# A change to a kernel

A Trainium2 kernel in raw Bass. Each change is traced through the code before it is run; then its result is given, and at the end why.

## The inputs

The reference program's inputs, by name, type and shape:

~~~text
L0_attn_x: float32 [16, 512, 128]
L0_attn_sf_w: float32 [128, 128]
L0_attn_sf_b: float32 [128]
L0_attn_mask: float32 [128, 128]
L0_attn_wq: float32 [128, 128]
L0_attn_bq: float32 [128]
L0_attn_wk: float32 [128, 128]
L0_attn_bk: float32 [128]
L0_attn_wv: float32 [128, 128]
L0_attn_bv: float32 [128]
L0_attn_wo: float32 [128, 128]
L0_attn_bo: float32 [128]
L0_attn_ff1_w: float32 [512, 128]
L0_attn_ff1_b: float32 [512]
L0_attn_ff2_w: float32 [128, 512]
L0_attn_ff2_b: float32 [128]
L0_attn_g1: float32 [128]
L0_attn_b1: float32 [128]
L0_attn_g2: float32 [128]
L0_attn_b2: float32 [128]
L0_attn_g3: float32 [128]
L0_attn_b3: float32 [128]
L0_ffn_wg: float32 [32, 128]
L0_ffn_w1: float32 [32, 128, 128]
L0_ffn_w2: float32 [32, 128, 128]
L0_ffn_w3: float32 [32, 128, 128]
L0_ffn_sw1: float32 [128, 128]
L0_ffn_sw2: float32 [128, 128]
L0_ffn_sw3: float32 [128, 128]
~~~

## The kernel

This version passes the check below. Parts that the changes do not touch are left out, as marked.

~~~python
from contextlib import ExitStack
import concourse.bass as bass
from concourse import mybir
FP32 = mybir.dt.float32
BF16 = mybir.dt.bfloat16
I32 = mybir.dt.int32
U32 = mybir.dt.uint32
ALU = mybir.AluOpType
ACT = mybir.ActivationFunctionType
AX = mybir.AxisListType.X
P = 128
NB, SEQ, D = 16, 512, 128
TILES = SEQ // P
NH, DH = 16, 8
FFC = 4
NE, TOPK, GROUPS, TOPG = 32, 4, 8, 4
GE = NE // GROUPS
NTOK = NB * SEQ
CAP = int(1.25 * NTOK * TOPK / NE)
CT = CAP // P
W_AT, ID_AT = D, D + NE
ROW = D + NE + 1
SLOTS = 20
PARTS_Q = (0, 1, 2, 0, 1, 0)
PARTS_K = (0, 0, 0, 1, 1, 2)
NS = len(PARTS_Q)
LN_EPS, SUM_EPS = 1e-5, 1e-9
PE_AT = {"t1": -18, "sf": -15, "t2": -10, "q": -9, "k": -7, "v": -5, "pv": (3, 5, 6, 5), "by_token": 9, "ct": 27, "wo": 29, "t3": 35, "ff1": (36, 37, 37, 38), "ff2": (41, 41, 42, 42), "t4": 48, "logits": 52, "counts": 67}
ACT_AT = {"n1T": -18, "n2T": -10, "q_out": -9, "k_out": -7, "q_part2": -7, "k_part2": -6, "save": 6, "ctT": 28, "n3T": 35, "h1": (36, 37, 37, 38), "x2T": 48, "exp": 55}
DVE_AT = {"stats0": -23, "aggr0": -22, "norm0": -19, "x1": -15, "stats1": -14, "aggr1": -13, "norm1": -11, "v_out": -3, "den": 9, "rden": 10, "ctx": 11, "xm": 29, "stats2": 31, "aggr2": 32, "norm2": 34, "xf": 42, "stats3": 43, "aggr3": 45, "norm3": 47, "lg": 52, "group_max": 53, "group_top": 54, "group_idx": 55, "ex_sum": 56, "rz": 57, "group_eq": 56, "group_left": 57, "masked": 58, "top": 59, "top_idx": 60, "top_eq": 61, "sel": 64, "pos": 68, "weight_sum": 68, "over": 69, "rws": 70, "chosen": 71, "slots8": 72, "idx": 73}
POOL_AT = {"xsf": -23, "rstd0": -22, "rstd1": -12, "x1b": -8, "xfb": -8, "q_less1": -8, "k_less1": -6, "q_less2": -6, "k_less2": -5, "rstd2": 32, "xs": 31, "rstd3": 46, "exs": 54, "sw": 58, "wm": 67, "row": 71, "scatter": (73, 74, 74, 75, 77, 77, 78, 78, 78, 79, 80, 81, 82, 83, 84, 85)}
FAR = 65536.0
class Batch:
    def __init__(self, r, k, copies=2):
        self.r, self.k, self.copies = r, k, copies
        self.n = copies * r + k
        self.par = k % copies
        self.half = r + k // copies
    def shift(self, by):
        return Batch(self.r, self.k + by, self.copies)
    def live(self):
        return not isinstance(self.n, int) or 0 <= self.n < NB
def after(engine, semaphore, value):
    if isinstance(value, int) and value <= 0:
        return
    engine.wait_ge(semaphore, value)
def due(b, slot, at):
    sequence = b.shift(-(at // SLOTS))
    return sequence if at % SLOTS == slot and sequence.live() else None
def done_before(sequence, at, other):
    count = sequence.n - (other - at) // SLOTS
    return min(count, NB) if isinstance(count, int) else count
def run_sequences(engine, iteration):
    for b in range(-2, 6):
        iteration(Batch(0, b))
    with engine.Fori(3, NB // 2 - 1) as r:
        iteration(Batch(r, 0))
        iteration(Batch(r, 1))
    for b in range(NB - 2, NB + 4):
        iteration(Batch(0, b))
def build(nc, x, sfT, maskT, wqT, wkT, wvT, woT, ff1T, ff2T, sf_b, bq, bk, bv, bo, ff1_b, ff2_b,
# ... lines 62 to 64 left out
    slots = nc.dram_tensor("slots", [NE * CAP, ROW], FP32, kind="Internal").ap()
    slots_v = slots.rearrange("(e c p) r -> e p c r", p=P, c=CT)
    ysum = [nc.dram_tensor(f"ysum{i}", [NTOK + CAP, D], FP32, kind="Internal").ap() for i in range(2)]
    ysum_v = [y[0:NTOK, :].rearrange("(b t p) d -> b p t d", p=P, t=TILES) for y in ysum]
    z = nc.dram_tensor("z", [NTOK, D], FP32, kind="Internal").ap()
    z_v = z.rearrange("(b t p) d -> b p t d", p=P, t=TILES)
    xT = nc.dram_tensor("xT", [NB, D, SEQ], FP32, kind="Internal").ap()
    with ExitStack() as ctx:
        place = ctx
        def sb(name, shape, dt=FP32):
            return place.enter_context(nc.sbuf_tensor(name, shape, dt))
        def pair(name, shape, dt=FP32):
            return [sb(f"{name}_{i}", shape, dt) for i in range(2)]
        def sem(name):
            return ctx.enter_context(nc.semaphore(name))
        SFT, MASKT, SFW = sb("SFT", [P, D]), sb("MASKT", [P, D]), sb("SFW", [P, D])
        WQ, WK, WV, WO = sb("WQ", [P, D]), sb("WK", [P, D]), sb("WV", [P, D]), sb("WO", [P, D])
        FF1, FF2 = sb("FF1", [P, FFC * P]), sb("FF2", [P, FFC, D])
        WG = sb("WG", [P, NE])
        SW1, SW2, SW3 = sb("SW1", [P, D]), sb("SW2", [P, D]), sb("SW3", [P, D])
        SFB, BV, BO, FF2B = sb("SFB", [P, D]), sb("BV", [P, D]), sb("BO", [P, D]), sb("FF2B", [P, D])
        BQ, BK, BQS = sb("BQ", [P, 1]), sb("BK", [P, 1]), sb("BQS", [P, 1])
        G1, B1, G2, B2 = sb("G1", [P, 1]), sb("B1", [P, 1]), sb("G2", [P, 1]), sb("B2", [P, 1])
        G3, B3, FF1B = sb("G3", [P, 1]), sb("B3", [P, 1]), sb("FF1B", [P, FFC])
        IDENT = sb("IDENT", [P, P])
        CAUSAL = sb("CAUSAL", [P, 2 * P])
        EARLIER, ALLONE = sb("EARLIER", [P, P], BF16), sb("ALLONE", [P, P], BF16)
        NEGHALF, EPS, ZERO, STEP = (sb(n, [P, TILES]) for n in ("NEGHALF", "EPS", "ZERO", "STEP"))
        IOTA_I = sb("IOTA_I", [P, NE], I32)
        IOTA_E, SLOT0 = sb("IOTA_E", [P, NE]), sb("SLOT0", [P, NE])
        TOK_I, TOK = sb("TOK_I", [P, CT], I32), sb("TOK", [P, CT])
        FILL = sb("FILL", [P, CT, ROW])
        TICK, HOLD, POOL_HOLD = sb("TICK", [P, 1]), sb("HOLD", [P, 9]), sb("POOL_HOLD", [P, TILES])
        HOLDS = pair("HOLDS", [P, 1])
        seq_scope = ExitStack()
        place = seq_scope
        X, X1B, XFB = pair("X", [P, TILES, D]), pair("X1B", [P, TILES, D]), pair("XFB", [P, TILES, D])
        X1 = sb("X1", [P, TILES, D])
        XM = sb("XM", [P, TILES, D])
        XS = sb("XS", [P, TILES, D])
        NORM_C, NORM_D = sb("NORM_C", [P, TILES, D]), sb("NORM_D", [P, TILES, D])
        NORM = [NORM_C, NORM_C, NORM_D]
        NORMT_C, NORMT_D = sb("NORMT_C", [P, SEQ]), sb("NORMT_D", [P, SEQ])
        NORMT = [NORMT_C, NORMT_C, NORMT_D]
        STATS = [sb(f"STATS{i}", [P, TILES, 6]) for i in range(4)]
        MV = [sb(f"MV{i}", [P, TILES, 2]) for i in range(4)]
        VE = [sb(f"VE{i}", [P, TILES]) for i in range(4)]
        RSTD = [sb(f"RSTD{i}", [P, TILES]) for i in range(4)]
        QF, KF = sb("QF", [P, SEQ]), sb("KF", [P, SEQ])
        QP = [sb(f"QP{i}", [P, SEQ], BF16) for i in range(3)]
        KP = [sb(f"KP{i}", [P, SEQ], BF16) for i in range(3)]
        QS, KS = pair("QS", [P, NH, SEQ], BF16), pair("KS", [P, NH, SEQ], BF16)
        VONE = pair("VONE", [P, TILES, NH, DH + 1])
        ATT = pair("ATT", [P, 5, 2, 512])
        OSB = sb("OSB", [P, SEQ])
        DEN, RDEN = sb("DEN", [P, TILES, 4]), sb("RDEN", [P, TILES, 4])
        CTX, CTXT = sb("CTX", [P, TILES, D]), sb("CTXT", [P, SEQ])
        H1 = sb("H1", [P, FFC, SEQ])
        ROWS = pair("ROWS", [P, TILES, ROW])
        X2T = sb("X2T", [P, SEQ])
        LG, ML = sb("LG", [P, TILES, NE]), sb("ML", [P, TILES, NE])
        GM, GM8 = sb("GM", [P, TILES, GROUPS]), sb("GM8", [P, TILES, 8])
        GI, IX = sb("GI", [P, TILES, 8], U32), sb("IX", [P, TILES, 8], U32)
        RMAX, ZSUM, RZ = sb("RMAX", [P, TILES]), sb("ZSUM", [P, TILES]), sb("RZ", [P, TILES])
        NEG, LEFT = sb("NEG", [P, TILES * GROUPS, TOPG]), sb("LEFT", [P, TILES * GROUPS])
        M8 = sb("M8", [P, TILES, 8])
        EQE = sb("EQE", [P, TILES, NE, TOPK])
        SEL = sb("SEL", [P, TILES + 1, NE], BF16)
        EXS, EX, SW, WM = (sb(n, [P, TILES, NE]) for n in ("EXS", "EX", "SW", "WM"))
        WS, WSE, RWS = sb("WS", [P, TILES]), sb("WSE", [P, TILES]), sb("RWS", [P, TILES])
        POS, PB, OVER, PO, PV = (sb(n, [P, TILES, NE]) for n in ("POS", "PB", "OVER", "PO", "PV"))
        CARRY, TOTAL = sb("CARRY", [P, NE]), sb("TOTAL", [P, NE])
        D8 = sb("D8", [P, TILES, 8])
        IDX = pair("IDX", [P, TILES, TOPK], I32)
        SC = ctx.enter_context(nc.psum_tensor("SC", [P, 4, 512], FP32))
        O = ctx.enter_context(nc.psum_tensor("O", [P, 512], FP32))
        LA = ctx.enter_context(nc.psum_tensor("LA", [P, 512], FP32))
        LB = ctx.enter_context(nc.psum_tensor("LB", [P, 512], FP32))
        LC = ctx.enter_context(nc.psum_tensor("LC", [P, 512], FP32))
        const_in, filled = sem("const_in"), sem("filled")
# ... lines 145 to 149 left out
        tok_next = sem("tok_next")
        setup_pool, setup_dve, setup_act = sem("setup_pool"), sem("setup_dve"), sem("setup_act")
        second_zeroed = sem("second_zeroed")
        dve_slots = sem("dve_slots")
# ... lines 154 to 168 left out
        (x2_ready, t4_done, x2T_ready, logits_done, lg_ready, rmax_ready, exs_ready, ex_ready, rz_ready,
         sw_ready, sel_ready, wm_ready, counts_done, pos_ready, carry_ready, rws_ready, row_ready,
         idx_ready) = (sem(n) for n in (
            "x2_ready", "t4_done", "x2T_ready", "logits_done", "lg_ready", "rmax_ready", "exs_ready", "ex_ready",
            "rz_ready", "sw_ready", "sel_ready", "wm_ready", "counts_done", "pos_ready", "carry_ready",
            "rws_ready", "row_ready", "idx_ready"))
        consts = [(SFT[:, :], sfT), (MASKT[:, :], maskT), (WQ[:, :], wqT), (WK[:, :], wkT), (WV[:, :], wvT),
                  (WO[:, :], woT), (FF1[:, :], ff1T), (FF2[:, :, :], ff2T.rearrange("(c f) d -> f c d", f=P)),
                  (WG[:, :], wgT), (SW1[:, :], sw1), (SW2[:, :], sw2), (SW3[:, :], sw3),
                  (SFB[:, :], sf_b.partition_broadcast(P)), (BV[:, :], bv.partition_broadcast(P)),
                  (BO[:, :], bo.partition_broadcast(P)), (FF2B[:, :], ff2_b.partition_broadcast(P)),
                  (BQ[:, :], bq), (BK[:, :], bk), (G1[:, :], g1), (B1[:, :], b1), (G2[:, :], g2),
                  (B2[:, :], b2), (G3[:, :], g3), (B3[:, :], b3), (FF1B[:, :], ff1_b)]
        CONST_IN = 16 * len(consts)
        SETUP_POOL, SETUP_DVE = 16, 10
        WHOLE = NTOK // CAP
        FILLS = NE + WHOLE + 3
        STACKED = 16 * 2 * NS
        SENT = 16 * TILES * TOPK
        seq_block = seq_scope.enter_context(nc.Block())
        @seq_block.sync
        def _(sp):
            sp.dma_start(X[0][:, :, :], x_v[0]).then_inc(x_in[0], 16)
            for dst, src in consts[0::2]:
                sp.dma_start(dst, src).then_inc(const_in, 16)
            def iteration(b):
                c, e, nxt = b.shift(1), b.shift(-2), b.shift(2)
                if nxt.live() and not (isinstance(nxt.n, int) and nxt.n == 0):
                    after(sp, x_used, nxt.n - 1)
                    sp.dma_start(X[nxt.par][:, :, :], x_v[bass.ds(nxt.n, 1)].rearrange("o p t d -> (o p) t d")
                                 ).then_inc(x_in[nxt.par], 16)
                if e.live():
                    sp.wait_ge(x2_ready, e.n + 1)
                    sp.dma_start(ysum_v[0][bass.ds(e.n, 1)].rearrange("o p t d -> (o p) t d"),
                                 ROWS[e.par][:, :, 0:D]).then_inc(y_stored[e.par], 16)
                    sp.wait_ge(x2T_ready, e.n + 1)
                    sp.dma_start(xT[bass.ds(e.n, 1)].rearrange("o d t -> (o d) t"), X2T[:, :]).then_inc(xT_saved, 16)
                if c.live():
                    after(sp, sc_ready, SLOTS * (c.n - 1))
                    if isinstance(c.n, int) and c.n == 1:
                        sp.wait_ge(second_zeroed, 2)
                    for stack, parts, order, ready in (
                            (QS, QP, PARTS_Q, (q01_ready, q2_ready, q3_ready)),
                            (KS, KP, PARTS_K, (k01_ready, k2_ready, k3_ready))):
                        for part in range(3):
                            sp.wait_ge(ready[part], c.n + 1)
                            for at in range(NS):
                                if order[at] == part:
                                    sp.dma_start(
                                        stack[c.par][DH * at:DH * (at + 1), :, :],
                                        parts[part][:, :].rearrange_multi_partition(
                                            "(d h) t -> d h t", d=DH).to_physical()
                                    ).then_inc(stack_in[c.par], 16)
            run_sequences(sp, iteration)
        @seq_block.gpsimd
        def _(pool):
            nc.gpsimd.memset(IDENT[:, :], 0.0).then_inc(setup_pool, 1)
            nc.gpsimd.memset(CAUSAL[:, :], 1.0).then_inc(setup_pool, 1)
# ... lines 227 to 229 left out
            nc.gpsimd.memset(ZERO[:, :], 0.0).then_inc(setup_pool, 1)
            nc.gpsimd.memset(STEP[:, :], float(SEQ)).then_inc(setup_pool, 1)
            nc.gpsimd.iota(IOTA_I[:, :], pattern=[[1, NE]], base=0, channel_multiplier=0).then_inc(setup_pool, 1)
            nc.gpsimd.iota(TOK_I[:, :], pattern=[[P, CT]], base=0, channel_multiplier=1).then_inc(setup_pool, 1)
# ... lines 234 to 244 left out
            nc.gpsimd.tensor_scalar(SLOT0[:, :], IOTA_E[:, :], float(CAP), 1.0, ALU.mult, ALU.add
                                    ).then_inc(setup_pool, 1)
            nc.gpsimd.memset(KS[0][:, :, :], 0.0).then_inc(setup_pool, 1)
            pool.wait_ge(const_in, CONST_IN)
            last_slot = pool.to_reg(NE * CAP - 1)
            def rstd(i, b):
                pool.wait_ge(aggr_done[i], b.n + 1)
                nc.gpsimd.tensor_tensor(VE[i][:, :], MV[i][:, :, 1], EPS[:, :], ALU.add).then_inc(eps_added[i], 1)
                pool.wait_ge(eps_added[i], b.n + 1)
                nc.gpsimd.tensor_tensor(RSTD[i][:, :], VE[i][:, :], NEGHALF[:, :], ALU.pow
                                        ).then_inc(rstd_ready[i], 1)
            def row_bc(vec):
                return vec[:, :].unsqueeze(1).to_broadcast([P, TILES, D])
            def scatter(f, at):
                tile, k = divmod(at, TOPK)
                if at == 0:
# ... lines 261 to 270 left out
            def iteration(b):
                for s in range(SLOTS):
                    if isinstance(b.n, int) and b.n == -1 and s in (4, 14):
                        nc.gpsimd.memset((QS, KS)[s == 14][1][:, :, :], 0.0).then_inc(second_zeroed, 1)
                    if c := due(b, s, POOL_AT["xsf"]):
                        pool.wait_ge(x_in[c.par], 16 * (c.half + 1))
# ... lines 277 to 331 left out
                    if f := due(b, s, POOL_AT["row"]):
# ... lines 333 to 337 left out
                        nc.gpsimd.tensor_tensor(ROWS[f.par][:, :, ID_AT], TOK[:, 0:TILES], ZERO[:, :], ALU.add
                                                ).then_inc(row_ready, 1)
                    for at in range(TILES * TOPK):
                        if f := due(b, s, POOL_AT["scatter"][at]):
                            scatter(f, at)
            run_sequences(pool, iteration)
        @seq_block.vector
        def _(dve):
            ticks = [0]
            def base(b):
                return (b.n + 2) * SLOTS
            nc.vector.memset(FILL[:, :, :], 0.0).then_inc(setup_dve, 1)
            nc.vector.memset(ALLONE[:, :], 1.0).then_inc(setup_dve, 1)
            nc.vector.memset(SEL[:, :, :], 0.0).then_inc(setup_dve, 1)
            nc.vector.memset(CARRY[:, :], 0.0).then_inc(setup_dve, 1)
            nc.vector.memset(O[:, :], 0.0).then_inc(setup_dve, 1)
            nc.vector.memset(QS[0][:, :, :], 0.0).then_inc(setup_dve, 1)
            dve.wait_ge(setup_pool, SETUP_POOL)
            for i in range(2):
                nc.vector.memset(VONE[i][:, :, :, DH:DH + 1], 1.0).then_inc(setup_dve, 1)
            dve.wait_ge(setup_dve, 1)
            nc.vector.tensor_scalar(FILL[:, :, ID_AT], TOK[:, :], float(NTOK), None, ALU.add).then_inc(setup_dve, 1)
            dve.wait_ge(const_in, CONST_IN)
            nc.vector.tensor_tensor(SFW[:, :], SFT[:, :], MASKT[:, :], ALU.mult).then_inc(setup_dve, 1)
            def hold(place):
                nc.vector.memset(HOLD[:, place:place + 1], 0.0)
            def stats(i, src):
                for t in range(TILES):
                    last = nc.vector.bn_stats(STATS[i][:, t, :], src[:, t, :])
                return last
            def aggregate(i):
                hold(i)
                for t in range(TILES):
                    last = nc.vector.bn_aggr(MV[i][:, t, :], STATS[i][:, t, :])
                last.then_inc(aggr_done[i], 1)
            def normalise(i, dst, src, b):
                dve.wait_ge(rstd_ready[i], b.n + 1)
                for t in range(TILES):
                    last = nc.vector.tensor_scalar(dst[:, t, 0:D], src[:, t, :], MV[i][:, t, 0:1],
                                                   RSTD[i][:, t:t + 1], ALU.subtract, ALU.mult)
                return last
            def tiles(psum):
                return psum[:, :].rearrange("p (t d) -> p t d", t=TILES)
            def mask_group(b, s):
                hg, j = divmod(s, 5)
# ... lines 383 to 398 left out
            def context(b, hg, step):
                lc = LC[:, :].rearrange("p (t h r) -> p t h r", t=TILES, h=4)
                if step == 0:
                    dve.wait_ge(ot_done, 4 * b.n + hg + 1)
                    return nc.vector.tensor_scalar(DEN[:, :, :], lc[:, :, :, DH], SUM_EPS, None, ALU.add)
                if step == 1:
                    return nc.vector.reciprocal(RDEN[:, :, :], DEN[:, :, :])
                dst = CTX[:, :, 4 * DH * hg:4 * DH * (hg + 1)].rearrange("p t (h c) -> p t h c", h=4)
                if hg == 0:
                    after(dve, ct_done, b.n)
                nc.vector.tensor_tensor(dst, lc[:, :, :, 0:DH],
                                        RDEN[:, :, :].unsqueeze(3).to_broadcast([P, TILES, 4, DH]),
                                        ALU.mult).then_inc(ctx_ready, 1)
                return None
            def iteration(b):
                for s in range(SLOTS):
# ... lines 415 to 437 left out
                    if c := due(b, s, DVE_AT["v_out"]):
                        dve.wait_ge(v_done, c.n + 1)
                        after(dve, pv_done, 4 * (c.n - 1))
                        nc.vector.tensor_tensor(
                            VONE[c.par][:, :, :, 0:DH], LA[:, :].rearrange("p (t h c) -> p t h c", t=TILES, h=NH),
                            BV[:, :].rearrange("p (h c) -> p h c", h=NH).unsqueeze(1).to_broadcast(
                                [P, TILES, NH, DH]), ALU.add).then_inc(v_ready, 1)
                        last = None
                    for step, name in enumerate(("den", "rden", "ctx")):
# ... lines 447 to 576 left out
        def _(act):
            def rows_of(y, first, last):
                return y[first:last, :].rearrange("(c p) d -> p c d", p=P)
            fills = [(slots_v[i], FILL[:, :, :]) for i in range(NE)]
            fills += [(rows_of(ysum[1], i * CAP, (i + 1) * CAP), FILL[:, :, 0:D]) for i in range(WHOLE)]
            fills += [(rows_of(ysum[1], WHOLE * CAP, NTOK), FILL[:, 0:(NTOK - WHOLE * CAP) // P, 0:D])]
            fills += [(rows_of(y, NTOK, NTOK + CAP), FILL[:, :, 0:D]) for y in ysum]
            assert len(fills) == FILLS
            for dst, src in consts[1::2]:
                act.dma_start(dst, src).then_inc(const_in, 16)
            act.wait_ge(setup_dve, SETUP_DVE - 1)
            act.wait_ge(const_in, CONST_IN)
            nc.scalar.mul(BQS[:, :], BQ[:, :], DH ** -0.5).then_inc(setup_act, 1)
            def relu_group(b, s):
                hg, j = divmod(s, 5)
                act.wait_ge(relu_dve, SLOTS * b.n + s + 1)
                if j == 0:
                    after(act, pv_done, 4 * b.n + hg - 1)
                src = SC[:, 2 * (s % 2):2 * (s % 2) + 2, :]
                dst = ATT[hg % 2][:, j, :, :]
                if j < 4:
                    lo = P if j < 2 else 2 * P
                    src, dst = src[:, :, lo:512], dst[:, :, lo:512]
                else:
                    src = src.rearrange("p a (h q) -> p (a h) q", h=2)[:, :, P:2 * P]
                    dst = dst.rearrange("p a (h q) -> p (a h) q", h=2)[:, :, P:2 * P]
                nc.scalar.activation(dst, src, ACT.Relu).then_inc(relu_act, 1)
            def save_context(b, hg):
                act.wait_ge(pv_done, 4 * b.n + hg + 1)
                after(act, ot_done, 4 * b.n + hg)
                nc.scalar.copy(OSB[:, :], O[:, :]).then_inc(o_saved, 1)
            def iteration(b):
                for s in range(SLOTS):
                    if isinstance(b.n, int) and 2 <= s < 13 and 0 <= 11 * b.n + s - 2 < FILLS:
                        dst, src = fills[11 * b.n + s - 2]
                        act.dma_start(dst, src).then_inc(filled, 16)
                    if b.live():
                        relu_group(b, s)
# ... lines 615 to 617 left out
                    if c := due(b, s, ACT_AT["n1T"]):
                        act.wait_ge(t1_done, c.n + 1)
                        after(act, v_done, c.n)
                        nc.scalar.activation(NORMT[0][:, :], LA[:, :], ACT.Identity, bias=B1[:, :],
                                             scale=G1[:, :]).then_inc(n1T_ready, 1)
                    if c := due(b, s, ACT_AT["n2T"]):
                        act.wait_ge(t2_done, c.n + 1)
                        act.wait_ge(sf_done, c.n + 1)
                        nc.scalar.activation(NORMT[1][:, :], LA[:, :], ACT.Identity, bias=B2[:, :],
                                             scale=G2[:, :]).then_inc(n2T_ready, 1)
                    if c := due(b, s, ACT_AT["q_out"]):
                        act.wait_ge(q_done, c.n + 1)
# ... lines 630 to 635 left out
                        nc.scalar.activation(QP[0][:, :], LA[:, :], ACT.Identity, bias=BQS[:, :],
                                             scale=DH ** -0.5).then_inc(q01_ready, 1)
                    if c := due(b, s, ACT_AT["k_out"]):
                        act.wait_ge(k_done, c.n + 1)
# ... lines 640 to 676 left out
        def _(pe):
            pe.wait_ge(setup_dve, SETUP_DVE)
            pe.wait_ge(setup_pool, SETUP_POOL)
            pe.wait_ge(const_in, CONST_IN)
            LA_USERS = {"t1": (n1T_ready, 1, 1), "logits": (lg_ready, 1, 1), "sf": (x1_ready, 1, 1),
                        "t2": (n2T_ready, 1, 1), "q": (q01_ready, 1, 1), "k": (k01_ready, 1, 1),
                        "v": (v_ready, 1, 1), "counts": (pos_ready, 1, 1)}
            LB_USERS = {"ct": (ctT_ready, 1, 1), "wo": (xm_ready, 1, 1),
                        "t3": (n3T_ready, 1, 1), "ff2": (xf_ready, 1, 1)}
            LC_USERS = {"t4": (x2T_ready, 1, 1)}
# ... lines 687 to 689 left out
            def start_of(user):
                if user.startswith("by_token"):
                    return PE_AT["by_token"] + 5 * int(user[-1])
                at = PE_AT[user.split("_")[0]]
                return at[int(user[-1]) if user.startswith("ff1") else 0] if isinstance(at, tuple) else at
            def bank_read(users, user, sequence):
                start = start_of(user)
                others = sorted((name for name in users if name != user),
                                key=lambda name: (start - start_of(name)) % SLOTS)
                for name in others[:1] if not isinstance(sequence.n, int) else others:
                    semaphore, counts, which = users[name]
                    count = done_before(sequence, start, start_of(name))
                    if not isinstance(count, int) or count > 0:
                        pe.wait_ge(semaphore, counts * (count - 1) + which)
            def transposes(psum, src):
                for t in range(TILES):
                    last = nc.tensor.transpose(psum[:, t * P:(t + 1) * P], src(t), IDENT[:, :])
                return last
            def by_token(psum, srcT, weight, width):
                for t in range(TILES):
                    last = nc.tensor.matmul(psum[:, t * width:(t + 1) * width], srcT[:, t * P:(t + 1) * P],
                                            weight, start=True, stop=True)
                return last
            def scores(b, s):
                hg, j = divmod(s, 5)
                if s == 0:
                    pe.wait_ge(stack_in[b.par], STACKED * (b.half + 1))
                after(pe, relu_act, SLOTS * b.n + s - 1)
                q, k = QS[b.par], KS[b.par]
                bank = 2 * (s % 2)
                def block(head, at, col, key):
                    return nc.tensor.matmul(SC[:, at, col:col + SEQ - key * P], k[:, head, key * P:(key + 1) * P],
                                            q[:, head, key * P:SEQ], start=True, stop=True)
                for i in range(2):
                    head = 4 * hg + 2 * (j % 2) + i
                    if j < 2:
                        last = block(head, bank + i, 0, 0)
                    elif j < 4:
                        block(head, bank + i, 0, 3)
                        last = block(head, bank + i, P, 1)
                    else:
                        block(4 * hg + 2 * i, bank + i, 0, 2)
                        last = block(4 * hg + 2 * i + 1, bank + i, 2 * P, 2)
                last.then_inc(sc_ready, 1)
            def context(b, hg, key):
                pe.wait_ge(relu_act, SLOTS * b.n + 5 * hg + (2, 4, 5, 4)[key])
                if key == 0:
                    pe.wait_ge(v_ready, b.n + 1)
                    after(pe, o_saved, 4 * b.n + hg)
                a = ATT[hg % 2]
                for i in range(4):
                    if key == 0:
                        att = a[:, i // 2, i % 2, :]
                    elif key == 1:
                        att = a[:, 2 + i // 2, i % 2, P:512]
                    elif key == 2:
                        att = a[:, 4, i // 2, 2 * P * (i % 2):2 * P * (i % 2 + 1)]
                    else:
                        att = a[:, 2 + i // 2, i % 2, 0:P]
                    last = nc.tensor.matmul(O[32 * i:32 * i + DH + 1, key * P:SEQ], VONE[b.par][:, key, 4 * hg + i, :],
                                            att, start=key == 0, stop=key == 2)
                if key == 2:
                    last.then_inc(pv_done, 1)
            def context_by_token(b, hg):
                pe.wait_ge(o_saved, 4 * b.n + hg + 1)
                bank_read(LC_USERS, f"by_token_{hg}", b)
                transposes(LC, lambda t: OSB[:, t * P:(t + 1) * P]).then_inc(ot_done, 1)
            def iteration(b):
                for s in range(SLOTS):
                    if b.live():
                        scores(b, s)
                    for key in (0, 1, 3, 2):
                        for hg in range(4):
                            if q := due(b, s, PE_AT["pv"][key] + 5 * hg):
                                context(q, hg, key)
                    for hg in range(4):
                        if q := due(b, s, PE_AT["by_token"] + 5 * hg):
# ... lines 767 to 788 left out
                    if c := due(b, s, PE_AT["v"]):
                        bank_read(LA_USERS, "v", c)
                        by_token(LA, NORMT[1], WV[:, :], D).then_inc(v_done, 1)
                    if d := due(b, s, PE_AT["ct"]):
                        pe.wait_ge(ctx_ready, 4 * (d.n + 1))
# ... lines 794 to 803 left out
                    for i in range(FFC):
                        if d := due(b, s, PE_AT["ff1"][i]):
# ... lines 806 to 808 left out
                            nc.tensor.matmul((LB, LC)[i % 2][:, :], FF1[:, i * P:(i + 1) * P], NORMT[2][:, :],
                                             start=True, stop=True).then_inc(ff1_done, 1)
                    for t in range(TILES):
                        if d := due(b, s, PE_AT["ff2"][t]):
# ... lines 813 to 844 left out
        LIST = pair("LIST", [P, CT, ROW])
        WCOL = pair("WCOL", [P, CT])
        IDS = pair("IDS", [P, CT], I32)
        XE, SH, HT = pair("XE", [P, SEQ]), pair("SH", [P, SEQ]), pair("HT", [P, SEQ])
        XSH = sb("XSH", [P, SEQ])
        OUTB, ZB = pair("OUTB", [P, CT, D]), sb("ZB", [P, TILES, D])
# ... lines 851 to 856 left out
        PAIRS = NE // 2
        SHARED = 2
        CHUNKS = [(0, 0, 4), (0, 4, 4), (0, 8, 2), (SHARED, 0, 2), (1, 0, 4), (1, 4, 4), (1, 8, 2), (SHARED, 2, 2)]
        NCH = len(CHUNKS)
        OWN = [k for k, ch in enumerate(CHUNKS) if ch[0] != SHARED]
        LISTED, ADDED = 16 * 5, 16 * CT
        T_BANK, H1_BANK = [SC[:, 0, :], SC[:, 1, :]], [SC[:, 2, :], SC[:, 3, :]]
        H3_BANK, OUT_BANK = [LA[:, :], LB[:, :]], [LC[:, :], O[:, :]]
        block = experts_scope.enter_context(nc.Block())
        def run_pairs(engine, pair_of):
            pair_of(0, True, False)
            with engine.Fori(1, PAIRS - 1) as p:
                pair_of(p, False, False)
            pair_of(PAIRS - 1, False, True)
        @block.sync
        def _(sp):
            for i in range(2):
                sp.wait_ge(rows_sent[i], SENT * NB // 2)
                sp.wait_ge(y_stored[i], 16 * NB // 2)
            sp.wait_ge(xT_saved, 16 * NB)
            def store_z(p):
                sp.wait_ge(out_saved, (p + 1) * NCH)
                sp.dma_start(z_v[bass.ds(p, 1)].rearrange("o p t d -> (o p) t d"), ZB[:, :, :]).then_inc(z_stored, 16)
            def pair_of(p, first, last):
                for q in range(2):
                    e = p * 2 + q
                    after(sp, out_saved, (p - 1) * NCH + 4 * q + 3)
                    sp.dma_start(LIST[q][:, :, :], slots_v[bass.ds(e, 1)].rearrange("o p c r -> (o p) c r")
                                 ).then_inc(list_in[q], 16)
                    sp.dma_start(WCOL[q][:, :].unsqueeze(2),
                                 slots_v[bass.ds(e, 1), :, :, bass.ds(e + W_AT, 1)].rearrange(
                                     "o p c r -> (o p) c r"), allow_slow_non_contiguous=True).then_inc(list_in[q], 16)
                    for dst, src in ((W1, w1), (W3, w3), (W2, w2)):
                        sp.dma_start(dst[q][:, :], src[bass.ds(e, 1)].rearrange("o i j -> (o i) j")
                                     ).then_inc(list_in[q], 16)
                if not first:
                    store_z(p - 1)
                sp.dma_start(XSH[:, :], xT[bass.ds(p, 1)].rearrange("o d t -> (o d) t")).then_inc(xsh_in, 16)
                if last:
                    store_z(p)
            run_pairs(sp, pair_of)
        @block.gpsimd
        def _(pool):
            def pair_of(p, first, last):
                for q in range(2):
                    pool.wait_ge(ids_ready, p * 2 + q + 1)
                    if not first:
                        pool.wait_ge(added[q], p * ADDED)
                    for k, (who, tile0, n) in enumerate(CHUNKS):
                        if who != q:
                            continue
                        if k % 4 < 2:
                            pool.wait_ge(out_saved, p * NCH + k + 1 + k % 4)
                            after(pool, held, p * 4 + q * 2 + k % 4)
                            nc.gpsimd.tensor_tensor(POOL_HOLD[:, :], ZERO[:, :], ZERO[:, :], ALU.add).then_inc(held, 1)
                        for tile in range(tile0, tile0 + n):
                            pool.indirect_dma_start(
                                out=ysum[q][:, :],
                                out_offset=bass.IndirectOffsetOnAxis(ap=IDS[q][:, tile:tile + 1], axis=0),
                                in_=OUTB[q][:, tile, :], in_offset=None, compute_op=ALU.add,
                            ).then_inc(added[q], 16)
            run_pairs(pool, pair_of)
        @block.scalar
        def _(act):
            def evacuate(p, j):
                act.wait_ge(tr_done, p * len(OWN) + j + 1)
                n = CHUNKS[OWN[j]][2] * P
                back = (p * NCH + OWN[j - 2] + 1) if j >= 2 else (p - 1) * NCH + OWN[j - 2] + 1
                after(act, h_done, back)
                nc.scalar.copy(XE[j % 2][:, 0:n], T_BANK[j % 2][:, 0:n]).then_inc(xe_ready, 1)
            def pair_of(p, first, last):
                if first:
                    evacuate(p, 0)
                for k, (who, tile0, n) in enumerate(CHUNKS):
                    nxt = (k + 1) % NCH
                    if nxt in OWN and not (last and nxt == 0):
                        evacuate(p + (nxt == 0), OWN.index(nxt))
                    act.wait_ge(h_done, p * NCH + k + 1)
                    after(act, ht_ready, p * NCH + k - 1)
                    nc.scalar.activation(SH[k % 2][:, 0:n * P], H1_BANK[k % 2][:, 0:n * P], ACT.Silu
                                         ).then_inc(silu_done, 1)
            run_pairs(act, pair_of)
        @block.vector
        def _(dve):
            def save(p, k):
                who, tile0, n = CHUNKS[k]
                dve.wait_ge(ffn_done, p * NCH + k + 1)
                src = OUT_BANK[k % 2][:, 0:n * P].rearrange("p (t d) -> p t d", d=D)
                if who == SHARED:
                    if tile0 == 0:
                        after(dve, z_stored, p * 16)
                    nc.vector.tensor_copy(ZB[:, tile0:tile0 + n, :], src).then_inc(out_saved, 1)
                else:
                    if tile0 == 0:
                        after(dve, added[who], p * ADDED)
                    nc.vector.tensor_tensor(
                        OUTB[who][:, tile0:tile0 + n, :], src,
                        WCOL[who][:, tile0:tile0 + n].unsqueeze(2).to_broadcast([P, n, D]), ALU.mult
                    ).then_inc(out_saved, 1)
            def pair_of(p, first, last):
                for k, (who, tile0, n) in enumerate(CHUNKS):
                    if who != SHARED and tile0 == 0:
                        dve.wait_ge(list_in[who], (p + 1) * LISTED)
                        after(dve, added[who], p * ADDED)
                        nc.vector.tensor_copy(IDS[who][:, :], LIST[who][:, :, ID_AT]).then_inc(ids_ready, 1)
                    dve.wait_ge(silu_done, p * NCH + k + 1)
                    after(dve, ffn_done, p * NCH + k - 1)
                    nc.vector.tensor_tensor(HT[k % 2][:, 0:n * P], SH[k % 2][:, 0:n * P],
                                            H3_BANK[k % 2][:, 0:n * P], ALU.mult).then_inc(ht_ready, 1)
                    if k > 0:
                        save(p, k - 1)
                    elif not first:
                        save(p - 1, NCH - 1)
                if last:
                    save(p, NCH - 1)
            run_pairs(dve, pair_of)
        @block.tensor
        def _(pe):
            def transpose(p, j):
                who, tile0, n = CHUNKS[OWN[j]]
                if tile0 == 0:
                    pe.wait_ge(list_in[who], (p + 1) * LISTED)
                after(pe, xe_ready, p * len(OWN) + j - 1)
                for t in range(n):
                    last = nc.tensor.transpose(T_BANK[j % 2][:, t * P:(t + 1) * P], LIST[who][:, tile0 + t, 0:D],
                                               IDENT[:, :])
                last.then_inc(tr_done, 1)
            def up(p, k):
                who, tile0, n = CHUNKS[k]
                if who == SHARED:
                    pe.wait_ge(xsh_in, (p + 1) * 16)
                    moving, first_w, third_w = XSH[:, tile0 * P:(tile0 + n) * P], SW1, SW3
                else:
                    j = OWN.index(k)
                    pe.wait_ge(xe_ready, p * len(OWN) + j + 1)
                    moving, first_w, third_w = XE[j % 2][:, 0:n * P], W1[who], W3[who]
                after(pe, ht_ready, p * NCH + k - 1)
                nc.tensor.matmul(H1_BANK[k % 2][:, 0:n * P], first_w[:, :], moving, start=True, stop=True)
                nc.tensor.matmul(H3_BANK[k % 2][:, 0:n * P], third_w[:, :], moving, start=True, stop=True
                                 ).then_inc(h_done, 1)
            def down(p, k):
                who, tile0, n = CHUNKS[k]
                pe.wait_ge(ht_ready, p * NCH + k + 1)
                after(pe, out_saved, p * NCH + k - 1)
                for t in range(n):
                    last = nc.tensor.matmul(OUT_BANK[k % 2][:, t * P:(t + 1) * P], HT[k % 2][:, t * P:(t + 1) * P],
                                            (SW2 if who == SHARED else W2[who])[:, :], start=True, stop=True)
                last.then_inc(ffn_done, 1)
            def pair_of(p, first, last):
                if first:
                    transpose(p, 0)
                for k in range(NCH):
                    nxt = (k + 1) % NCH
                    if nxt in OWN and not (last and nxt == 0):
                        transpose(p + (nxt == 0), OWN.index(nxt))
                    up(p, k)
                    if k > 0:
                        down(p, k - 1)
                    elif not first:
                        down(p - 1, NCH - 1)
                if last:
                    down(p, NCH - 1)
            run_pairs(pe, pair_of)
# ... lines 1020 to 1022 left out
        DEPTH = 8
        Y0, Y1, Z, RES = ([sb(f"{name}_{i}", [P, TILES, D]) for i in range(DEPTH)] for name in ("Y0", "Y1", "Z", "RES"))
        FSTATS, FMV = ([sb(f"{name}_{i}", [P, TILES, width]) for i in range(DEPTH)]
                       for name, width in (("FSTATS", 6), ("FMV", 2)))
        FVE, FRSTD = ([sb(f"{name}_{i}", [P, TILES]) for i in range(DEPTH)] for name in ("FVE", "FRSTD"))
# ... lines 1028 to 1031 left out
        block = final_scope.enter_context(nc.Block())
        def run_last(engine, step, lag):
            for b in range(DEPTH):
                step(Batch(0, b, DEPTH))
            with engine.Fori(1, NB // DEPTH) as r:
                for k in range(DEPTH):
                    step(Batch(r, k, DEPTH))
            for b in range(NB, NB + lag):
                step(Batch(0, b, DEPTH))
        @block.sync
        def _(sp):
            for q in range(2):
                sp.wait_ge(added[q], ADDED * PAIRS)
            sp.wait_ge(z_stored, 16 * PAIRS)
            def load(b):
                after(sp, res_ready, b.n - DEPTH + 1)
                for dst, src in ((Y0, ysum_v[0]), (Y1, ysum_v[1]), (Z, z_v)):
                    sp.dma_start(dst[b.par][:, :, :], src[bass.ds(b.n, 1)].rearrange("o p t d -> (o p) t d")
                                 ).then_inc(y_in[b.par], 16)
            run_last(sp, load, 0)
        @block.gpsimd
        def _(pool):
            def step(b):
                if b.live():
                    pool.wait_ge(part_ready, b.n + 1)
                    nc.gpsimd.tensor_tensor(Y0[b.par][:, :, :], Y0[b.par][:, :, :], Z[b.par][:, :, :], ALU.add
                                            ).then_inc(sum_ready, 1)
                a = b.shift(-2)
                if a.live():
                    pool.wait_ge(faggr_done, a.n + 1)
                    nc.gpsimd.tensor_tensor(FVE[a.par][:, :], FMV[a.par][:, :, 1], EPS[:, :], ALU.add
                                            ).then_inc(feps_added, 1)
                    pool.wait_ge(feps_added, a.n + 1)
                    nc.gpsimd.tensor_tensor(FRSTD[a.par][:, :], FVE[a.par][:, :], NEGHALF[:, :], ALU.pow
                                            ).then_inc(frstd_ready, 1)
            run_last(pool, step, 2)
        @block.vector
        def _(dve):
            def step(b):
                if b.live():
                    dve.wait_ge(y_in[b.par], 48 * (b.half + 1))
                    nc.vector.tensor_tensor(Y0[b.par][:, :, :], Y0[b.par][:, :, :], Y1[b.par][:, :, :], ALU.add
                                            ).then_inc(part_ready, 1)
                a = b.shift(-1)
                if a.live():
                    dve.wait_ge(sum_ready, a.n + 1)
                    for t in range(TILES):
                        last = nc.vector.bn_stats(FSTATS[a.par][:, t, :], Y0[a.par][:, t, :])
                    last.then_inc(fstats_done, 1)
                a = b.shift(-3)
                if a.live():
                    dve.wait_ge(frstd_ready, a.n + 1)
                    after(dve, out_stored[a.par], 16 * a.half)
                    for t in range(TILES):
                        last = nc.vector.tensor_scalar(RES[a.par][:, t, :], Y0[a.par][:, t, :], FMV[a.par][:, t, 0:1],
                                                       FRSTD[a.par][:, t:t + 1], ALU.subtract, ALU.mult)
                    last.then_inc(res_ready, 1)
                a = b.shift(-1)
                if a.live():
                    dve.wait_ge(fstats_done, a.n + 1)
                    after(dve, res_ready, a.n - DEPTH + 1)
                    nc.vector.memset(HOLDS[a.k % 2][:, :], 0.0)
                    for t in range(TILES):
                        last = nc.vector.bn_aggr(FMV[a.par][:, t, :], FSTATS[a.par][:, t, :])
                    last.then_inc(faggr_done, 1)
            run_last(dve, step, 3)
        @block.scalar
        def _(act):
            def store(b):
                act.wait_ge(res_ready, b.n + 1)
                act.dma_start(out_v[bass.ds(b.n, 1)].rearrange("o p t d -> (o p) t d"), RES[b.par][:, :, :]
                              ).then_inc(out_stored[b.par], 16)
            run_last(act, store, 0)
            for stored in out_stored:
                act.wait_ge(stored, 16 * NB // DEPTH)
        final_scope.close()
_INS = ["x", "sfT", "maskT", "wqT", "wkT", "wvT", "woT", "ff1T", "ff2T", "sf_b", "bq", "bk", "bv", "bo", "ff1_b",
        "ff2_b", "g1", "b1", "g2", "b2", "g3", "b3", "wgT", "w1", "w2", "w3", "sw1", "sw2", "sw3"]
def kernel(**inputs):
# ... lines 1111 to 1116 left out
    def by_width(w):
        w = _np.asarray(w)
        return w.reshape(NH, DH, -1).transpose(1, 0, 2).reshape(w.shape[0], -1)
    def col(v):
        return _np.asarray(v).reshape(-1, 1)
    laid = {"x": a["x"], "sfT": a["sf_w"].T, "maskT": a["mask"].T, "wqT": by_width(a["wq"]).T,
# ... lines 1123 to 1130 left out
    for name in _INS:
        v = _np.ascontiguousarray(laid[name])
        arrays[f"in_{name}_dram"] = v
        args.append(nc.dram_tensor(f"in_{name}_dram", v.shape, _mybir.dt.from_np(v.dtype), kind="ExternalInput").ap())
    args.append(nc.dram_tensor("out_0_dram", (NB, SEQ, D), _mybir.dt.float32, kind="ExternalOutput").ap())
# ... lines 1136 to 1139 left out
~~~

## The check

Each version is built for the chip and then run in the instruction-level simulator with its race detector on. The run must end, and the outputs must be finite and agree with the reference within bounds. A version can fail by a data race, a semaphore race, a deadlock, NaN or inf, wrong values, a read of memory that it has not written, or a refusal by the build. The simulator fills memory that was never written with NaN and refuses most reads of bytes that still belong to an earlier tile.

## Change 1, to the kernel above

~~~diff
--- before.py
+++ after.py
@@ -24,6 +24,7 @@
 PARTS_Q = (0, 1, 2, 0, 1, 0)
 PARTS_K = (0, 0, 0, 1, 1, 2)
 NS = len(PARTS_Q)
+SIDES, NH2, DEPTH_S = 2, NH // 2, 8
 LN_EPS, SUM_EPS = 1e-5, 1e-9
 PE_AT = {"t1": -18, "sf": -15, "t2": -10, "q": -9, "k": -7, "v": -5, "pv": (3, 5, 6, 5), "by_token": 9, "ct": 27, "wo": 29, "t3": 35, "ff1": (36, 37, 37, 38), "ff2": (41, 41, 42, 42), "t4": 48, "logits": 52, "counts": 67}
 ACT_AT = {"n1T": -18, "n2T": -10, "q_out": -9, "k_out": -7, "q_part2": -7, "k_part2": -6, "save": 6, "ctT": 28, "n3T": 35, "h1": (36, 37, 37, 38), "x2T": 48, "exp": 55}
@@ -113,7 +114,7 @@
         QF, KF = sb("QF", [P, SEQ]), sb("KF", [P, SEQ])
         QP = [sb(f"QP{i}", [P, SEQ], BF16) for i in range(3)]
         KP = [sb(f"KP{i}", [P, SEQ], BF16) for i in range(3)]
-        QS, KS = pair("QS", [P, NH, SEQ], BF16), pair("KS", [P, NH, SEQ], BF16)
+        QS, KS = pair("QS", [P, NH2, SEQ], BF16), pair("KS", [P, NH2, SEQ], BF16)
         VONE = pair("VONE", [P, TILES, NH, DH + 1])
         ATT = pair("ATT", [P, 5, 2, 512])
         OSB = sb("OSB", [P, SEQ])
@@ -172,15 +173,17 @@
             "x2_ready", "t4_done", "x2T_ready", "logits_done", "lg_ready", "rmax_ready", "exs_ready", "ex_ready",
             "rz_ready", "sw_ready", "sel_ready", "wm_ready", "counts_done", "pos_ready", "carry_ready",
             "rws_ready", "row_ready", "idx_ready"))
-        consts = [(SFT[:, :], sfT), (MASKT[:, :], maskT), (WQ[:, :], wqT), (WK[:, :], wkT), (WV[:, :], wvT),
+        consts = [(SFT[:, :], sfT), (MASKT[:, :], maskT), (H1[:, 0, 0:D], wqT), (H1[:, 1, 0:D], wkT), (WV[:, :], wvT),
                   (WO[:, :], woT), (FF1[:, :], ff1T), (FF2[:, :, :], ff2T.rearrange("(c f) d -> f c d", f=P)),
                   (WG[:, :], wgT), (SW1[:, :], sw1), (SW2[:, :], sw2), (SW3[:, :], sw3),
                   (SFB[:, :], sf_b.partition_broadcast(P)), (BV[:, :], bv.partition_broadcast(P)),
                   (BO[:, :], bo.partition_broadcast(P)), (FF2B[:, :], ff2_b.partition_broadcast(P)),
-                  (BQ[:, :], bq), (BK[:, :], bk), (G1[:, :], g1), (B1[:, :], b1), (G2[:, :], g2),
+                  *[(bias[SIDES * 32 * i:SIDES * 32 * (i + 1), :], col.rearrange(
+                      "(d h i) o -> i d h o", d=DH, i=SIDES)[i]) for bias, col in ((BQ, bq), (BK, bk))
+                    for i in range(SIDES)], (G1[:, :], g1), (B1[:, :], b1), (G2[:, :], g2),
                   (B2[:, :], b2), (G3[:, :], g3), (B3[:, :], b3), (FF1B[:, :], ff1_b)]
         CONST_IN = 16 * len(consts)
-        SETUP_POOL, SETUP_DVE = 16, 10
+        SETUP_POOL, SETUP_DVE = 16, 12
         WHOLE = NTOK // CAP
         FILLS = NE + WHOLE + 3
         STACKED = 16 * 2 * NS
@@ -190,7 +193,7 @@
         def _(sp):
             sp.dma_start(X[0][:, :, :], x_v[0]).then_inc(x_in[0], 16)
             for dst, src in consts[0::2]:
-                sp.dma_start(dst, src).then_inc(const_in, 16)
+                sp.dma_start(dst, src, allow_slow_non_contiguous=True).then_inc(const_in, 16)
             def iteration(b):
                 c, e, nxt = b.shift(1), b.shift(-2), b.shift(2)
                 if nxt.live() and not (isinstance(nxt.n, int) and nxt.n == 0):
@@ -215,9 +218,9 @@
                             for at in range(NS):
                                 if order[at] == part:
                                     sp.dma_start(
-                                        stack[c.par][DH * at:DH * (at + 1), :, :],
+                                        stack[c.par][at:P:DEPTH_S, :, :],
                                         parts[part][:, :].rearrange_multi_partition(
-                                            "(d h) t -> d h t", d=DH).to_physical()
+                                            "(g h) t -> g h t", g=SIDES * DH).to_physical()
                                     ).then_inc(stack_in[c.par], 16)
             run_sequences(sp, iteration)
         @seq_block.gpsimd
@@ -359,6 +362,10 @@
             nc.vector.tensor_scalar(FILL[:, :, ID_AT], TOK[:, :], float(NTOK), None, ALU.add).then_inc(setup_dve, 1)
             dve.wait_ge(const_in, CONST_IN)
             nc.vector.tensor_tensor(SFW[:, :], SFT[:, :], MASKT[:, :], ALU.mult).then_inc(setup_dve, 1)
+            for i, weight in enumerate((WQ, WK)):
+                nc.vector.tensor_copy(weight[:, :].rearrange("p (i d h) -> p i d h", i=SIDES, d=DH),
+                                      H1[:, i, 0:D].rearrange("p (d h i) -> p i d h", d=DH, i=SIDES)
+                                      ).then_inc(setup_dve, 1)
             def hold(place):
                 nc.vector.memset(HOLD[:, place:place + 1], 0.0)
             def stats(i, src):
@@ -583,8 +590,8 @@
             fills += [(rows_of(y, NTOK, NTOK + CAP), FILL[:, :, 0:D]) for y in ysum]
             assert len(fills) == FILLS
             for dst, src in consts[1::2]:
-                act.dma_start(dst, src).then_inc(const_in, 16)
-            act.wait_ge(setup_dve, SETUP_DVE - 1)
+                act.dma_start(dst, src, allow_slow_non_contiguous=True).then_inc(const_in, 16)
+            act.wait_ge(setup_dve, SETUP_DVE - 3)
             act.wait_ge(const_in, CONST_IN)
             nc.scalar.mul(BQS[:, :], BQ[:, :], DH ** -0.5).then_inc(setup_act, 1)
             def relu_group(b, s):
@@ -718,18 +725,24 @@
                 q, k = QS[b.par], KS[b.par]
                 bank = 2 * (s % 2)
                 def block(head, at, col, key):
-                    return nc.tensor.matmul(SC[:, at, col:col + SEQ - key * P], k[:, head, key * P:(key + 1) * P],
-                                            q[:, head, key * P:SEQ], start=True, stop=True)
-                for i in range(2):
-                    head = 4 * hg + 2 * (j % 2) + i
-                    if j < 2:
-                        last = block(head, bank + i, 0, 0)
-                    elif j < 4:
-                        block(head, bank + i, 0, 3)
-                        last = block(head, bank + i, P, 1)
-                    else:
-                        block(4 * hg + 2 * i, bank + i, 0, 2)
-                        last = block(4 * hg + 2 * i + 1, bank + i, 2 * P, 2)
+                    side = P // SIDES * (head % SIDES)
+                    rows = slice(side, side + P // SIDES)
+                    return nc.tensor.matmul(SC[:, at, col:col + SEQ - key * P],
+                                            k[rows, head // SIDES, key * P:(key + 1) * P],
+                                            q[rows, head // SIDES, key * P:SEQ], start=True, stop=True)
+                head = 4 * hg + 2 * (j % 2)
+                if j < 2:
+                    block(head, bank, 0, 0)
+                    last = block(head + 1, bank + 1, 0, 0)
+                elif j < 4:
+                    block(head, bank, 0, 3)
+                    block(head + 1, bank + 1, 0, 3)
+                    block(head, bank, P, 1)
+                    last = block(head + 1, bank + 1, P, 1)
+                else:
+                    for pair_at in range(2):
+                        block(4 * hg + 2 * pair_at, bank, 2 * P * pair_at, 2)
+                        last = block(4 * hg + 2 * pair_at + 1, bank + 1, 2 * P * pair_at, 2)
                 last.then_inc(sc_ready, 1)
             def context(b, hg, key):
                 pe.wait_ge(relu_act, SLOTS * b.n + 5 * hg + (2, 4, 5, 4)[key])
@@ -743,7 +756,7 @@
                     elif key == 1:
                         att = a[:, 2 + i // 2, i % 2, P:512]
                     elif key == 2:
-                        att = a[:, 4, i // 2, 2 * P * (i % 2):2 * P * (i % 2 + 1)]
+                        att = a[:, 4, i % 2, 2 * P * (i // 2):2 * P * (i // 2 + 1)]
                     else:
                         att = a[:, 2 + i // 2, i % 2, 0:P]
                     last = nc.tensor.matmul(O[32 * i:32 * i + DH + 1, key * P:SEQ], VONE[b.par][:, key, 4 * hg + i, :],
~~~

### Trace

1. The diff in order.
   - Constants `SIDES, NH2, DEPTH_S = 2, 8, 8`.
   - `QS`, `KS` shrink to `[P, 8, SEQ]`.
   - `wqT`, `wkT` are loaded into `H1[:, 0, 0:D]` and `H1[:, 1, 0:D]`.
   - `BQ`, `BK` are loaded as two 64-partition halves each, and `SETUP_DVE` goes from 10 to 12.
   - Constant DMAs take `allow_slow_non_contiguous=True`.
   - Stack DMAs write `stack[c.par][at:P:DEPTH_S, :, :]` from a `(g h) t` view with g = 16.
   - DVE gains two `tensor_copy` into `WQ`, `WK`.
   - ACT waits for `SETUP_DVE - 3`.
   - `scores` contracts over 64 rows, the side being `head % SIDES`, with a new issue order and a new head placement for j = 4.
   - `context` key 2 reads `ATT` with i % 2 and i // 2 swapped.

2. Counts. `consts` had 25 entries; two bias entries become four, giving 27. `CONST_IN` is 16 × len, so 432; SP issues 14 and ACT 13, each +16, total 432. On `setup_dve`: FILL, ALLONE, SEL, CARRY, O, QS[0] make 6, two VONE make 8, FILL ids 9, SFW 10, the copies 11 and 12. ACT's old wait was 10 − 1 = 9; the new one is 12 − 3 = 9, still the FILL ids increment, which the fills need. PE waits for 12. No count disagrees.

3. Does the staging in `H1` collide? Writers are two constant DMAs; the DVE copies read after `dve.wait_ge(const_in, CONST_IN)`, which needs every constant DMA whole. The later writer is ACT's h1 activation, whose lines are left out; its input is the ff1 matmul, and PE issues nothing before `pe.wait_ge(setup_dve, SETUP_DVE)`, by which time both copies are complete. `WQ` and `WK` are also read by PE only behind that wait. Closed, given that h1 waits for its matmul.

4. Column permutation. `by_width` puts feature (head, d) at column 16d + head. The source view `"p (d h i) -> p i d h"` has head = 2h + i and strides 1, 16, 2; the destination column is 64i + 8d + h. Both have shape [128, 2, 8, 8], partition plus three free dims, the same rank as the existing `VONE` write. So partition 64i + 8d + h of QP holds head 2h + i, component d.

5. Bias. `col.rearrange("(d h i) o -> i d h o")[i]` walks elements 16d + 2h + i in d, h order into partitions 64i + 8d + h. That matches step 4 for `BQ`, and `BQS` follows from it; `BK` too. The destination shape is [64, 1] and the source [8, 8, 1]: 64 elements each, but different ranks. Would the builder insist on equal shapes? The printed lines do not settle this, and the Trainium skill does not say. On the source side d and h fold to one step of 2, so a balancer has an easy case. This remains a residual doubt about the build, not a traced fault. That the host side passes `bq` through `by_width` is on omitted lines; the old weight order needed it.

6. Stack DMA. For at = 0, the rows are 0, 8, …, 120: 16 rows. For at = 5, they are 5, 13, …, 125: again 16. Destination shape is [16, 8, 512]; the source with g = 16 has h = 8, so [16, 8, 512]. Source partition 8g + h with g = 8i + d is head 2h + i. It lands in partition 64i + 8d + at, free index h. The destination steps partitions in dim 0 only, as the Trainium skill's page "DMA: Bandwidth & Descriptors" asks of an SBUF-side pattern. The source still steps partitions in a later dim, which that page warns mis-addresses; here `.to_physical()` rewrites the view, and that method handled the same kind of view before. The six interleaved destinations are disjoint rows. Increments are 12 × 16 = 192 = `STACKED`.

7. Are rows 8d + 6 and 8d + 7 of each side written? The memsets of `QS[0]`, `KS[0]` and, at b.n = −1, of both second buffers cover all partitions, and the DMAs never touch those rows. Stack 0's DMAs stand behind `q01_ready` and `k01_ready`, reached only after PE's setup waits; stack 1's first wait for `second_zeroed` 2. Reuse waits for `sc_ready` at 20(c.n − 1): at c.n = 2 that is 20, all of sequence 0's groups. The zero rows contribute 0.

8. Scores values. For head 5: side 64, rows 64 to 127, index 2; those rows hold head 2·2 + 1 = 5. Both operands start at the same partition, 0 or 64, legal row-tile starts, and six parts × eight components are contracted as before. Parts per `at` pair through `PARTS_Q` and `PARTS_K` unchanged.

9. Row tiles and PSUM. The page "PSUM — Partial Sum Buffer" warns that different row tiles must not write one bank × quadrant at once. Do they? j < 2: head is even, since 4hg + 2(j % 2) is even, so side 0 goes to `bank` and side 1 to `bank + 1`. j = 2, 3: the order is bank, bank+1, bank, bank+1 with the same sides. j = 4: heads 4hg and 4hg + 2 go to `bank`, the odd ones to `bank + 1`. Thus banks 0 and 2 see side 0 only, 1 and 3 side 1 only. In `seq_block`, full-height matmuls go to O, LA, LB, LC, other banks. Across slots, s reuses the banks of s − 2, behind `relu_act` ≥ 20b + s − 1. First trip s = 2 waits for 1, which is group 0's. No meeting.

10. One increment for two row tiles: can `sc_ready` fire with the side 0 matmul pending? The page "TensorE: Matmul & The Clock Gate" states that concurrent matmuls start and end in program order, and that one increment on the last is sound. For j = 4 the last is N = 256 like its partner. That closes it.

11. j = 4 placement. Bank a now holds heads 4hg + a at columns 0:256 and 4hg + 2 + a at 256:512. `context` key 2 reads `a[:, 4, i % 2, 256·(i // 2) : …]`: i = 1 gives bank 1, columns 0:256; i = 2 gives bank 0, columns 256:512. Both match. ACT's j = 4 view takes columns P:2P of every block, alike for all heads. `mask_group` is partly left out; a causal mask is the same for each head, and the block geometry is unchanged. For j < 4 the bank per head is as before: head 4hg + 2(j % 2) + i in bank + i. Within j = 2, columns 0:128 and 128:512 are disjoint, each with `start=True` and nothing accumulated.

12. Space: `QS` and `KS` halve; nothing grows.

13. Weighing. Layout, bias, stack and score indices agree with each other; counts agree; no new pair of accesses is unordered. The riskiest new access is the pair of 64-row matmuls on different row tiles, closed by `block(head + 1, bank + 1, 0, 0)` keeping each side in its own bank. The remaining doubt is the [64, 1] against [8, 8, 1] bias DMA at build. The forecast is a pass.

Verdict before the run: it passes the check (chance of passing: 80 in 100).

### Result

The version passed the check. It also gave the right result on a Trainium2 chip.

## Why change 1 passed

A near version failed with a data race:

~~~text
PsumBankConflict: PSUM bank conflict (core 0): PE WRITE(SC) and the earlier PE WRITE(SC) both use PSUM bank 1, partitions 0-31, and nothing orders them: the earlier instruction is PE instruction #40 and engine PE is only synchronized with PE instructions through #26. PSUM collision: two Tensor Engine matmuls from different row tiles (stationary operands at SBUF partitions 64 and 0, tiling mode 64x128) write the same PSUM bank quadrant (partitions 0-127 and 0-127) without ordering. The PE array runs different row tiles of one tiling mode concurrently; on trn2 this is NRT error 1004 (PSUM_COLLISION) at 4 or more fp32 columns per matmul and silently wrong sums at 1-2 columns.
[cut]
~~~

From that version to this one:

~~~diff
--- before.py
+++ after.py
@@ -741,8 +741,7 @@
                     last = block(head + 1, bank + 1, P, 1)
                 else:
-                    block(4 * hg, bank, 0, 2)
-                    block(4 * hg + 3, bank + 1, 2 * P, 2)
-                    block(4 * hg + 2, bank + 1, 0, 2)
-                    last = block(4 * hg + 1, bank, 2 * P, 2)
+                    for pair_at in range(2):
+                        block(4 * hg + 2 * pair_at, bank, 2 * P * pair_at, 2)
+                        last = block(4 * hg + 2 * pair_at + 1, bank + 1, 2 * P * pair_at, 2)
                 last.then_inc(sc_ready, 1)
             def context(b, hg, key):
@@ -758,5 +757,5 @@
                         att = a[:, 2 + i // 2, i % 2, P:512]
                     elif key == 2:
-                        att = a[:, 4, i // 2, 2 * P * (i % 2):2 * P * (i % 2 + 1)]
+                        att = a[:, 4, i % 2, 2 * P * (i // 2):2 * P * (i // 2 + 1)]
                     else:
                         att = a[:, 2 + i // 2, i % 2, 0:P]
~~~

The likeliest break is a PSUM collision. Even heads now contract over partitions 0-63 and odd heads over 64-127, so neighbouring score matmuls sit in different row tiles. The rule, from the message and the PSUM skill page: two row tiles of one tiling mode must not write one bank × quadrant unordered, and order on the tensor queue does not count as ordering.

The j = 4 branch carries four heads in two banks. Its loop sends `block(4 * hg + 2 * pair_at, bank, ...)` (even heads) to one bank and `block(4 * hg + 2 * pair_at + 1, bank + 1, ...)` (odd heads) to the other. The j < 4 lines split the same way.

The near version wrote `block(4 * hg + 3, bank + 1, 2 * P, 2)` and then `block(4 * hg + 2, bank + 1, 0, 2)`: rows 64-127 and 0-63 into one bank, at disjoint columns. At s = 4, `bank` is 0, so heads 3 and 2 share SC bank 1. That fits the message's bank 1 and partitions 64 and 0, so this is likely the pair; the message gives no source line. In the near version heads 0 and 1 share `bank` in the same way.

The new placement gives correct values because key 2 reads `a[:, 4, i % 2, 2 * P * (i // 2):...]`, matching it.

The trace in hindsight. The forecast was right. Step 9 decided it, and its j = 4 bank placement is exactly where the near version differs; step 11 matched the reader to it.

Step 13 is too narrow in naming what closes the risk: "closed by `block(head + 1, bank + 1, 0, 0)`". That line runs only for j < 2; for j = 2 and 3 the four `block` lines of their branch close it, and for j = 4 the `pair_at` loop does.

Recounted and right: 27 constants, 432, 12 setup increments, 192, heads and columns.

The pass settles step 5's doubt on the bias DMA shapes for the build, and the values on simulator and chip. Step 6 leaned on builder behaviour for `.to_physical()`, also borne out. Steps 3, 5 and 11 leaned in part on left-out lines (h1, `bq` layout, `mask_group`).

To carry over. When a matmul's contraction is split into row tiles, list for every branch which start partition writes which PSUM bank between two waits. Two row tiles of one tiling mode that write one bank × quadrant without ordering collide even at disjoint columns, and the consumer's index must follow any new placement.
